# A change to a kernel

A Trainium2 kernel in Tile. Each change is traced through the code before it is run; then its result is given, and at the end why.

## The kernel

This version passes the check below.

~~~python
import math
from contextlib import ExitStack
import numpy as np
import concourse.bass as bass
import concourse.bacc as bacc
import concourse.tile as tile
from concourse import mybir
from concourse.bass_utils import run_bass_kernel_spmd
from concourse.masks import make_identity
from concourse._compat import with_exitstack
F32 = mybir.dt.float32
I32 = mybir.dt.int32
AF = mybir.ActivationFunctionType
ALU = mybir.AluOpType
AX = mybir.AxisListType
PSUM = bass.MemoryType.PSUM
P = 128
T = 256
H = 16
D = 8
BT = 4
BLK = BT * P
E0, FF = 8, 512
E1 = 15
HID = 384
EPS = 1e-5
NEG = -1e30
ROWS = ("b_v0", "b_c", "gamma", "beta", "b_v3", "b_proj", "b_router", "b_r2")
def row_a(m):
    return 8 * ((m + 1) % 4)
def tables(nb):
    f = np.float32
    p = np.arange(P)
    strip, inner = p // 32, p % 32
    own = np.stack([(inner // 8) == m for m in range(4)], 1).astype(f)
    first = np.stack([inner == row_a(m) for m in range(4)], 1).astype(f)
    second = np.stack([inner == row_a(m) + 1 for m in range(4)], 1).astype(f)
    scale = f(1.0 / math.sqrt(D))
    t = {}
    freqs = (f(1.0) / f(10000.0) ** (np.arange(0, D, 2, dtype=f) / f(D))).astype(f)
    ang = np.arange(T, dtype=f)[:, None] * freqs[None, :]
    pair = (p % D) // 2
    t["cos"] = np.cos(ang).astype(f)[:, pair].T
    t["sin"] = np.sin(ang).astype(f)[:, pair].T * np.where(p % 2 == 0, f(-1), f(1))[:, None]
    ang2 = np.arange(nb, dtype=f)[:, None] * freqs[None, :]
    which, sign = (p % D) % (D // 2), np.where(p % D < D // 2, f(1), f(-1))
    turn = (np.cos(ang2).astype(f)[:, which] + np.sin(ang2).astype(f)[:, which] * sign).T
    t["qmask"] = own * scale
    t["kmask"] = own
    t["qmask2"] = (turn[:, :, None] * own[:, None, :] * scale).reshape(P, nb * 4)
    t["kmask2"] = (turn[:, :, None] * own[:, None, :]).reshape(P, nb * 4)
    t["krow"] = first
    t["zero"] = np.zeros((P, 1), f)
    slope = np.stack([0.5 ** (4 * strip + m + 1) for m in range(4)], 1).astype(f)
    t["qrow3"] = second * slope
    pos = np.arange(T, dtype=f)
    t["krow3"] = (first[:, :, None] + second[:, :, None] * pos).reshape(P, 4 * T)
    tri = np.where(p[None, :] <= p[:, None], f(0), f(NEG))
    t["mask3"] = np.concatenate([tri, np.zeros((P, P), f), tri], 1)
    t["upper"] = (p[:, None] < p[None, :]).astype(f)
    t["pick8"] = np.broadcast_to(np.arange(E0, 0, -1, dtype=f), (P, E0))
    t["pick15"] = np.broadcast_to(np.arange(E1, 0, -1, dtype=f), (P, E1))
    at, n = {}, 0
    for k, v in t.items():
        at[k] = (n, n + v.shape[1])
        n += v.shape[1]
    return np.ascontiguousarray(np.concatenate(list(t.values()), 1), dtype=f), at
@with_exitstack
def four_layers(ctx: ExitStack, tc: tile.TileContext, a: dict, out: bass.AP, at: dict):
    nc = tc.nc
    V, S, G, PE = nc.vector, nc.scalar, nc.gpsimd, nc.tensor
    N = a["x"].shape[0]
    NT = N // P
    NBLK = N // BLK
    CAP = max(math.ceil(N * 2 * 1.25 / E0), 1)
    const = ctx.enter_context(tc.tile_pool(name="const", bufs=1))
    wts = ctx.enter_context(tc.tile_pool(name="wts", bufs=1))
    work = ctx.enter_context(tc.tile_pool(name="work", bufs=2))
    small = ctx.enter_context(tc.tile_pool(name="small", bufs=3))
    ps = ctx.enter_context(tc.tile_pool(name="ps", bufs=1, space=PSUM))
    def bank(tag, bufs, name):
        return ps.tile([P, BLK], F32, tag=tag, bufs=bufs, name=name)
    def mm_bank(name):
        return bank("mm", 2, name)
    def po_bank(name):
        return bank("po", 1, name)
    def tr_bank(name):
        return bank("tr", 1, name)
    xb = [const.tile([P, BT, P], F32, tag=f"x{i}", name=f"x{i}") for i in range(NBLK)]
    def load_x(i):
        nc.sync.dma_start(
            xb[i], a["x"][i * BLK : (i + 1) * BLK, :].rearrange("(t p) d -> p t d", p=P)
        )
    def load(name, shape=None, src=None, dtype=F32, tag=None):
        src = a[name] if src is None else src
        t = wts.tile(list(shape or src.shape), dtype, tag=tag or name, name=name)
        nc.sync.dma_start(t, src)
        return t
    for i in range(NBLK):
        load_x(i)
    tab = load("tables")
    def c(name):
        return tab[:, at[name][0] : at[name][1]]
    cols = load("cols")
    rows_w = a["rows"].shape[1]
    rows = load("rows", (P, rows_w), a["rows"].partition_broadcast(P))
    row = {}
    n = 0
    for name in ROWS:
        w = {"b_router": E1, "b_r2": E0}.get(name, P)
        row[name] = rows[:, n : n + w]
        n += w
    def load_moe(l):
        w1 = load(f"W1_{l}", (P, E0, FF), a[f"W1_{l}"].rearrange("e d f -> d e f"), tag="moe1")
        w2 = load(
            f"W2_{l}", (P, E0, FF // P, P), a[f"W2_{l}"].rearrange("e (c p) d -> p e c d", p=P), tag="moe2"
        )
        return w1, w2
    wr0 = load("Wr_0")
    wa0 = load("attn_0")
    moe = {0: load_moe(0)}
    wbc = load("bc_1")
    wr1 = load("router_1")
    sw = load("shared_1")
    ew1 = load("eW1", (P, E1, P), a["eW1"].rearrange("e d h -> d e h"))
    ew2 = load("eW2", (P, E1, P), a["eW2"].rearrange("e h d -> h e d"))
    eb1 = load("eb1")
    eb2 = load("eb2")
    wa2 = load("attn_2")
    wr2 = load("Wr_2")
    b1_2 = load("b1_2")
    b2_2 = load("b2_2")
    wa3 = load("attn_3")
    wproj = load("proj_3")
    ident = const.tile([P, P], F32, tag="ident", name="ident")
    make_identity(nc, ident)
    ones = const.tile([P, P], F32, tag="ones", name="ones")
    V.memset(ones, 1.0)
    eps = const.tile([P, 1], F32, tag="eps", name="eps")
    V.memset(eps, EPS)
    vaug = []
    for i in range(2):
        t = const.tile([P, BT, H, 32], F32, tag=f"vaug{i}", name=f"vaug{i}")
        G.memset(t, 0.0)
        G.memset(t[:, :, :, D : D + 1], 1.0)
        vaug.append(t)
    maxs = const.tile([P, 2, 4, P], F32, tag="maxs", name="maxs")
    G.memset(maxs, 0.0)
    def normalize(srcs, dst_of, name):
        n = len(srcs) * BT
        mv = small.tile([P, n, 2], F32, tag="mv", name=f"mv_{name}")
        for i, src in enumerate(srcs):
            st = small.tile([P, BT, 6], F32, tag="bnst", name=f"bnst_{name}_{i}")
            for t in range(BT):
                V.bn_stats(st[:, t, :], src[:, t, :])
                V.bn_aggr(mv[:, i * BT + t, :], st[:, t, :])
        sd = small.tile([P, n], F32, tag="sd", name=f"sd_{name}")
        S.activation(sd, mv[:, :, 1], AF.Sqrt, bias=eps)
        rs = small.tile([P, n], F32, tag="rstd", name=f"rstd_{name}")
        V.reciprocal(rs, sd)
        for i, src in enumerate(srcs):
            dst = dst_of(i)
            for t in range(BT):
                k = i * BT + t
                V.tensor_scalar(
                    dst[:, t, :], src[:, t, :], mv[:, k, 0:1], rs[:, k : k + 1], ALU.subtract, ALU.mult
                )
    xn, xT = {}, {}
    def pre_norm(l, blks):
        for i in blks:
            xn[i] = work.tile([P, BT, P], F32, tag="xn", bufs=4, name=f"xn{l}_{i}")
        normalize([xb[i] for i in blks], lambda k: xn[blks[k]], f"{l}_{blks[0]}")
        for i in blks:
            tr = tr_bank(f"trx{l}_{i}")
            for t in range(BT):
                PE.transpose(tr[:, t * P : (t + 1) * P], xn[i][:, t, :], ident)
            xT[i] = work.tile([P, BLK], F32, tag="xT", bufs=8, name=f"xT{l}_{i}")
            S.copy(xT[i], tr)
    def route(l, n, ne, k, logits, bias, pick, gates):
        nm = f"{l}_{n}_{nc.next_id()}"
        def wide(tag):
            return small.tile([P, n, ne], F32, tag=tag, bufs=2 if tag == "cur" else 1, name=f"{tag}_{nm}")
        def thin(tag):
            return small.tile([P, n], F32, tag=tag, bufs=2, name=f"{tag}_{nm}")
        def over(x):
            return x.unsqueeze(2).to_broadcast([P, n, ne])
        def along(x):
            return x.unsqueeze(1).to_broadcast([P, n, ne])
        lg = wide("lg")
        if bias is None:
            V.tensor_copy(lg, logits)
        else:
            V.tensor_tensor(lg, logits, along(bias), ALU.add)
        mx = thin("mx")
        V.tensor_reduce(mx, lg, AX.X, ALU.max)
        V.tensor_tensor(lg, lg, over(mx), ALU.subtract)
        S.activation(lg, lg, AF.Exp)
        sm = thin("sm")
        V.tensor_reduce(sm, lg, AX.X, ALU.add)
        rs = thin("rs")
        V.reciprocal(rs, sm)
        pr = wide("pr")
        V.tensor_tensor(pr, lg, over(rs), ALU.mult)
        cur, sel = pr, None
        for i in range(k):
            mx = thin("mx")
            V.tensor_reduce(mx, cur, AX.X, ALU.max)
            key = wide("lg")
            V.tensor_tensor(key, cur, over(mx), ALU.is_equal)
            V.tensor_tensor(key, key, along(pick), ALU.mult)
            mk = thin("mk")
            V.tensor_reduce(mk, key, AX.X, ALU.max)
            hot = wide("hot")
            V.tensor_tensor(hot, key, over(mk), ALU.is_equal)
            if i < k - 1:
                nxt = wide("cur")
                V.scalar_tensor_tensor(nxt, hot, -2.0, cur, ALU.mult, ALU.add)
                cur = nxt
            if sel is None:
                sel = wide("sel")
                V.tensor_copy(sel, hot)
            else:
                V.tensor_tensor(sel, sel, hot, ALU.add)
        V.tensor_tensor(gates, pr, sel, ALU.mult)
    def capacity(g):
        def wide(name):
            return work.tile([P, E0, NT], F32, tag="hT", bufs=6, name=name)
        def over(x):
            return x.unsqueeze(2).to_broadcast([P, E0, NT])
        def total(x, name):
            part = small.tile([P, E0], F32, tag="cap_part", name=f"part_{name}")
            V.tensor_reduce(part, x, AX.X, ALU.add)
            tot = po_bank(f"tot_{name}")
            PE.matmul(tot[:, :E0], ones, part, start=True, stop=True)
            return tot[:, :E0]
        thr = const.tile([P, E0], I32, tag="cap_thr", name="cap_thr")
        V.memset(thr, 0)
        cmp = wide("cap_cmp")
        for bit in range(29, -1, -1):
            cand = small.tile([P, E0], I32, tag="cap_cand", name=f"cand{bit}")
            V.tensor_scalar(cand, thr, 1 << bit, None, ALU.bitwise_or)
            V.tensor_tensor(cmp, g, over(cand.bitcast(F32)), ALU.is_ge)
            tot = total(cmp, f"b{bit}")
            hit = small.tile([P, E0], I32, tag="cap_hit", name=f"hit{bit}")
            V.tensor_scalar(hit, tot, float(CAP), None, ALU.is_ge)
            V.scalar_tensor_tensor(thr, hit, bit, thr, ALU.logical_shift_left, ALU.bitwise_or)
        tf = over(thr.bitcast(F32))
        above = wide("cap_above")
        V.tensor_tensor(above, g, tf, ALU.is_gt)
        V.tensor_tensor(cmp, g, tf, ALU.is_equal)
        room = const.tile([P, E0], F32, tag="cap_room", name="cap_room")
        V.tensor_scalar(room, total(above, "above"), -1.0, float(CAP), ALU.mult, ALU.add)
        flat = cmp.rearrange("p e t -> p (e t)")
        sums = po_bank("cap_sums")
        PE.matmul(sums[:, : E0 * NT], ones, flat, start=True, stop=True)
        keep = wide("cap_keep")
        V.memset(keep, 1.0)
        V.memset(keep[:, :, 0:1], 0.0)
        run = wide("cap_run")
        runf = run.rearrange("p e t -> p (e t)")
        V.tensor_tensor_scan(
            runf, keep.rearrange("p e t -> p (e t)"), sums[:, : E0 * NT], 0.0, ALU.mult, ALU.add
        )
        V.tensor_tensor(runf, runf, sums[:, : E0 * NT], ALU.subtract)
        own = po_bank("cap_own")
        PE.matmul(own[:, : E0 * NT], c("upper"), flat, start=True, stop=True)
        V.tensor_tensor(runf, runf, own[:, : E0 * NT], ALU.add)
        V.tensor_tensor(run, run, over(room), ALU.is_lt)
        V.tensor_tensor(run, run, cmp, ALU.mult)
        V.tensor_tensor(run, run, above, ALU.add)
        V.tensor_tensor(g, g, run, ALU.mult)
    def project(w, i, name):
        pq = mm_bank(name)
        PE.matmul(pq, w, xT[i], start=True, stop=True)
        return pq
    def qk_block(l, i):
        got = []
        for s in range(2):
            f = work.tile([P, BLK], F32, tag=f"qk{s}", name=f"qk{s}_{l}_{i}")
            if l == 0:
                u = work.tile([P, BLK], F32, tag="rope", bufs=1, name=f"rope{s}_{i}")
                for k, (dst, ang) in enumerate(((f, "cos"), (u, "sin"))):
                    pq = project(wa0[:, (2 * s + k) * P : (2 * s + k + 1) * P], i, f"pqk{s}{k}_{i}")
                    V.scalar_tensor_tensor(
                        dst.rearrange("p (b t) -> p b t", t=T),
                        pq.rearrange("p (b t) -> p b t", t=T),
                        cols[:, 2 * s + k : 2 * s + k + 1],
                        c(ang).unsqueeze(1).to_broadcast([P, BLK // T, T]),
                        ALU.add,
                        ALU.mult,
                    )
                G.tensor_tensor(f, f, u, ALU.add)
            else:
                w = wa2 if l == 2 else wa3
                pq = project(w[:, s * P : (s + 1) * P], i, f"pqk{s}_{l}_{i}")
                if l == 2:
                    S.copy(f, pq)
                else:
                    S.activation(f, pq, AF.Identity, bias=cols[:, 4 + s : 5 + s])
            got.append(f)
        return got
    def values(l, i):
        w = {0: wa0[:, 4 * P : 5 * P], 2: wa2[:, 2 * P : 3 * P], 3: wa3[:, 2 * P : 3 * P]}[l]
        pv = mm_bank(f"pv{l}_{i}")
        for t in range(BT):
            PE.matmul(pv[:, t * P : (t + 1) * P], xT[i][:, t * P : (t + 1) * P], w, start=True, stop=True)
        va = vaug[i % 2]
        src = pv.rearrange("p (t h d) -> p t h d", t=BT, h=H)
        dst = va[:, :, :, 0:D]
        if l == 2:
            V.tensor_copy(dst, src)
        else:
            b = row[f"b_v{l}"].rearrange("p (h d) -> p h d", d=D)
            V.tensor_tensor(dst, src, b.unsqueeze(1).to_broadcast([P, BT, H, D]), ALU.add)
        return va
    def attention(l, i):
        qf, kf = qk_block(l, i)
        va = values(l, i)
        causal = l == 3
        if causal:
            G.tensor_tensor(
                xb[i], xb[i], row["b_proj"].unsqueeze(1).to_broadcast([P, BT, P]), ALU.add
            )
        for bb in range(BLK // T):
            b = i * (BLK // T) + bb
            nm = f"{l}_{b}"
            tk = slice(bb * T, (bb + 1) * T)
            q0 = work.tile([P, 4, T], F32, tag="q0", name=f"q0_{nm}")
            ka = work.tile([P, 4, T], F32, tag="ka", name=f"ka_{nm}")
            qm = c("qmask2")[:, b * 4 : b * 4 + 4] if l == 2 else c("qmask")
            km = c("kmask2")[:, b * 4 : b * 4 + 4] if l == 2 else c("kmask")
            for m in range(4):
                qrow = c("qrow3")[:, m : m + 1] if causal else c("zero")
                G.tensor_scalar(q0[:, m, :], qf[:, tk], qm[:, m : m + 1], qrow, ALU.mult, ALU.add)
                if causal:
                    V.scalar_tensor_tensor(
                        ka[:, m, :], kf[:, tk], km[:, m : m + 1],
                        c("krow3")[:, m * T : (m + 1) * T], ALU.mult, ALU.add,
                    )
                else:
                    G.tensor_scalar(
                        ka[:, m, :], kf[:, tk], km[:, m : m + 1], c("krow")[:, m : m + 1], ALU.mult, ALU.add
                    )
            mx = maxs
            qa = work.tile([P, 4, T], F32, tag="qa", bufs=1, name=f"qa_{nm}")
            for m in range(4):
                for j in range(4):
                    st = slice(32 * j, 32 * j + 32)
                    at_col = 32 * j + row_a(m)
                    s1 = bank("s", 3, f"s1_{nm}_{m}{j}")
                    if not causal:
                        for q in range(2):
                            PE.matmul(
                                s1[:, q * T : (q + 1) * T], q0[st, m, q * P : (q + 1) * P], ka[st, m, :],
                                start=True, stop=True,
                            )
                        V.tensor_reduce(
                            mx[:, :, m, at_col], s1.rearrange("p (q k) -> p q k", q=2), AX.X, ALU.max
                        )
                    else:
                        PE.matmul(s1[:, 0:P], q0[st, m, 0:P], ka[st, m, 0:P], start=True, stop=True)
                        PE.matmul(s1[:, P : P + T], q0[st, m, P:T], ka[st, m, :], start=True, stop=True)
                        for q, (lo, hi) in enumerate(((0, P), (P, P + T))):
                            junk = work.tile([P, T], F32, tag="junk", name=f"junk_{nm}_{m}{j}{q}")
                            V.tensor_tensor_reduce(
                                junk[:, : hi - lo], s1[:, lo:hi], c("mask3")[:, lo:hi], 1.0, -3e38,
                                ALU.add, ALU.max, mx[:, q, m, at_col : at_col + 1],
                            )
                if m % 2:
                    tr = tr_bank(f"trm_{nm}_{m}")
                    for k in range(2):
                        for q in range(2):
                            PE.transpose(
                                tr[:, k * T + q * P : k * T + (q + 1) * P], mx[:, q, m - 1 + k, :], ident
                            )
                    V.tensor_tensor(
                        qa[:, m - 1 : m + 1, :].rearrange("p m t -> p (m t)"),
                        q0[:, m - 1 : m + 1, :].rearrange("p m t -> p (m t)"),
                        tr, ALU.subtract,
                    )
            y = work.tile([P, 2, P], F32, tag="y", name=f"y_{nm}")
            for m in range(4):
                pr = []
                for j in range(4):
                    st = slice(32 * j, 32 * j + 32)
                    s2 = bank("s", 3, f"s2_{nm}_{m}{j}")
                    w = P + T if causal else 2 * T
                    PE.matmul(s2[:, 0:T], ka[st, m, 0:P], qa[st, m, :], start=True, stop=True)
                    PE.matmul(
                        s2[:, T:w], ka[st, m, P:T], qa[st, m, 2 * T - w :], start=True, stop=True
                    )
                    e = work.tile([P, 2 * T], F32, tag="e", bufs=5, name=f"e_{nm}_{m}{j}")
                    S.activation(e[:, :w], s2[:, :w], AF.Exp)
                    if causal:
                        dg = e.rearrange("p (g k) -> p g k", g=2)[:, :, 0:P]
                        G.affine_select(
                            dg, dg, pattern=[[0, 2], [1, P]], compare_op=ALU.is_ge, fill=0.0,
                            base=0, channel_multiplier=-1,
                        )
                    pr.append(e)
                av = bank("av", 1, f"av_{nm}_{m}")
                for k in range(2):
                    for j in range(4):
                        w0 = P if causal and k else 0
                        PE.matmul(
                            av[32 * j : 32 * j + 32, w0:T],
                            va[:, 2 * bb + k, 4 * j + m, :],
                            pr[j][:, k * T : k * T + T - w0],
                            start=k == 0, stop=k == 1,
                        )
                avs = work.tile([P, T], F32, tag="avs", name=f"avs_{nm}_{m}")
                V.tensor_copy(avs, av[:, :T])
                tr = tr_bank(f"tra_{nm}_{m}")
                for q in range(2):
                    PE.transpose(tr[:, q * P : (q + 1) * P], avs[:, q * P : (q + 1) * P], ident)
                t4 = tr[:, :T].rearrange("p (q j d) -> p q j d", q=2, d=32)
                rc = small.tile([P, 2, 4, 1], F32, tag="rc", name=f"rc_{nm}_{m}")
                V.reciprocal(rc, t4[:, :, :, D : D + 1])
                V.tensor_tensor(
                    y.rearrange("p q (j f) -> p q j f", f=32)[:, :, :, 8 * m : 8 * m + 8],
                    t4[:, :, :, 0:D], rc.to_broadcast([P, 2, 4, D]), ALU.mult,
                )
            xs = xb[i][:, 2 * bb : 2 * bb + 2, :]
            if not causal:
                G.tensor_tensor(xs, xs, y, ALU.add)
            else:
                tr = tr_bank(f"try_{nm}")
                for q in range(2):
                    PE.transpose(tr[:, q * P : (q + 1) * P], y[:, q, :], ident)
                yT = work.tile([P, T], F32, tag="yT", name=f"yT_{nm}")
                S.copy(yT, tr[:, :T])
                po = po_bank(f"poy_{nm}")
                for q in range(2):
                    PE.matmul(po[:, q * P : (q + 1) * P], yT[:, q * P : (q + 1) * P], wproj, start=True, stop=True)
                V.tensor_tensor(xs, xs, po[:, :T].rearrange("p (q d) -> p q d", q=2), ALU.add)
    def logits_of(i, w, ne, po, at_tile):
        for t in range(BT):
            k = at_tile + t
            PE.matmul(po[:, k * ne : (k + 1) * ne], xT[i][:, t * P : (t + 1) * P], w, start=True, stop=True)
    def add_gated(i, po, gate):
        for t in range(BT):
            V.scalar_tensor_tensor(
                xb[i][:, t, :], po[:, t * P : (t + 1) * P], gate(t), xb[i][:, t, :], ALU.mult, ALU.add
            )
    def experts(l, i, w1, w2, bias, gate):
        nf = FF // P
        for e in range(E0):
            hs = []
            for f in range(nf):
                hT = work.tile([P, BLK], F32, tag="hT", bufs=6, name=f"hT{l}_{i}_{e}{f}")
                hs.append(hT)
                ph = mm_bank(f"ph{l}_{i}_{e}{f}")
                PE.matmul(ph, w1[:, e, f * P : (f + 1) * P], xT[i], start=True, stop=True)
                if bias is None:
                    S.activation(hT, ph, AF.Relu)
                else:
                    S.activation(hT, ph, AF.Relu, bias=bias[:, e * nf + f : e * nf + f + 1])
            po = po_bank(f"po{l}_{i}_{e}")
            for t in range(BT):
                for f in range(nf):
                    PE.matmul(
                        po[:, t * P : (t + 1) * P], hs[f][:, t * P : (t + 1) * P], w2[:, e, f, :],
                        start=f == 0, stop=f == nf - 1,
                    )
            add_gated(i, po, lambda t: gate(e, t))
    def gates_T(l, i, g, ne):
        tr = tr_bank(f"trg{l}_{i}")
        for t in range(BT):
            PE.transpose(tr[:ne, t * P : (t + 1) * P], g[:, t, :], ident)
        gT = work.tile([ne, BLK], F32, tag="gT", bufs=1, name=f"gT{l}_{i}")
        V.tensor_copy(gT, tr[:ne, :])
        return gT
    def add_rows(i, po):
        xf = xb[i].rearrange("p t d -> p (t d)")
        V.tensor_tensor(xf, xf, po, ALU.add)
    g0 = const.tile([P, E0, NT], F32, tag="g0", name="g0")
    lg0 = bank("av", 1, "lg0")
    for i in range(0, NBLK, 2):
        blks = list(range(i, min(i + 2, NBLK)))
        pre_norm(0, blks)
        for k in blks:
            logits_of(k, wr0, E0, lg0, k * BT)
    route(
        0, NT, E0, 2, lg0[:, : NT * E0].rearrange("p (t e) -> p t e", e=E0), None, c("pick8"),
        g0.rearrange("p e t -> p t e"),
    )
    capacity(g0)
    for i in range(NBLK):
        attention(0, i)
        experts(0, i, *moe[0], None, lambda e, t, i=i: g0[:, e, i * BT + t : i * BT + t + 1])
    lam = const.tile([P, 3], F32, tag="lam", name="lam")
    S.activation(lam[:, 0:1], cols[:, 6:7], AF.Exp, scale=-1.0)
    V.tensor_scalar(lam[:, 0:1], lam[:, 0:1], 1.0, None, ALU.add)
    V.reciprocal(lam[:, 0:1], lam[:, 0:1])
    V.tensor_scalar(lam[:, 1:2], lam[:, 0:1], -1.0, 1.0, ALU.mult, ALU.add)
    V.tensor_tensor(lam[:, 2:3], lam[:, 1:2], cols[:, 7:8], ALU.mult)
    decay = const.tile([P, BLK], F32, tag="decay", name="decay")
    V.memset(decay, 1.0)
    V.tensor_scalar(decay, decay, lam[:, 0:1], None, ALU.mult)
    V.memset(decay.rearrange("p (b t) -> p b t", t=T)[:, :, 0:1], 0.0)
    def recurrence(blks):
        zs = {}
        for i in blks:
            pb = mm_bank(f"pb_{i}")
            PE.matmul(pb, wbc[:, 0:P], xT[i], start=True, stop=True)
            v = work.tile([P, BLK], F32, tag="qk0", name=f"v1_{i}")
            S.activation(v, pb, AF.Identity, bias=lam[:, 2:3], scale=lam[:, 1:2])
            h = work.tile([P, BLK], F32, tag="qk1", name=f"h1_{i}")
            V.tensor_tensor_scan(h, decay, v, 0.0, ALU.mult, ALU.add)
            po = po_bank(f"po1_{i}")
            for t in range(BT):
                PE.matmul(
                    po[:, t * P : (t + 1) * P], h[:, t * P : (t + 1) * P], wbc[:, P : 2 * P],
                    start=True, stop=True,
                )
            z = zs[i] = work.tile([P, BT, P], F32, tag="z", bufs=2, name=f"z_{i}")
            V.tensor_tensor(z, xn[i], po.rearrange("p (t d) -> p t d", t=BT), ALU.add)
            G.tensor_tensor(z, z, row["b_c"].unsqueeze(1).to_broadcast([P, BT, P]), ALU.add)
        normalize([zs[i] for i in blks], lambda k: zs[blks[k]], f"z_{blks[0]}")
        for i in blks:
            z = zs[i]
            G.tensor_tensor(z, z, row["gamma"].unsqueeze(1).to_broadcast([P, BT, P]), ALU.mult)
            G.tensor_tensor(z, z, row["beta"].unsqueeze(1).to_broadcast([P, BT, P]), ALU.add)
            G.tensor_tensor(xb[i], xb[i], z, ALU.add)
    def experts_1(i):
        lg = po_bank(f"lg1_{i}")
        logits_of(i, wr1, E1, lg, 0)
        cw = small.tile([P, BT, E1 + 1], F32, tag="cw", name=f"cw_{i}")
        V.memset(cw[:, :, E1 : E1 + 1], 1.0)
        route(
            1, BT, E1, 3, lg[:, : BT * E1].rearrange("p (t e) -> p t e", e=E1), row["b_router"],
            c("pick15"), cw[:, :, 0:E1],
        )
        cT = gates_T(1, i, cw, E1 + 1)
        for e in range(-1, E1):
            w1 = sw[:, 0:P] if e < 0 else ew1[:, e, :]
            w2 = sw[:, P : 2 * P] if e < 0 else ew2[:, e, :]
            b1 = cols[:, 8:9] if e < 0 else eb1[:, e : e + 1]
            ph = mm_bank(f"ph1_{i}_{e}")
            PE.matmul(ph, w1, xT[i], start=True, stop=True)
            hT = work.tile([P, BLK], F32, tag="hT", bufs=6, name=f"h1T_{i}_{e}")
            S.activation(hT, ph, AF.Relu, bias=b1)
            po = po_bank(f"po1_{i}_{e}")
            for t in range(BT):
                s = slice(t * P, (t + 1) * P)
                PE.matmul(po[:, s], hT[:, s], w2, start=True, stop=e >= 0)
                if e < 0:
                    PE.matmul(po[:, s], cT[:, s], eb2, start=False, stop=True)
            if e < 0:
                add_rows(i, po)
            else:
                add_gated(i, po, lambda t: cw[:, t, e : e + 1])
    for i in range(0, NBLK, 2):
        blks = list(range(i, min(i + 2, NBLK)))
        pre_norm(1, blks)
        recurrence(blks)
        for k in blks:
            experts_1(k)
    moe[2] = load_moe(2)
    for i in range(0, NBLK, 2):
        blks = list(range(i, min(i + 2, NBLK)))
        pre_norm(2, blks)
        for k in blks:
            attention(2, k)
            lg = po_bank(f"lg2_{k}")
            logits_of(k, wr2, E0, lg, 0)
            g = small.tile([P, BT, E0], F32, tag="g2", name=f"g2_{k}")
            route(
                2, BT, E0, 1, lg[:, : BT * E0].rearrange("p (t e) -> p t e", e=E0), row["b_r2"],
                c("pick8"), g,
            )
            gT = gates_T(2, k, g, E0)
            po = po_bank(f"pb2_{k}")
            for t in range(BT):
                s = slice(t * P, (t + 1) * P)
                PE.matmul(po[:, s], gT[:, s], b2_2, start=True, stop=True)
            add_rows(k, po)
            experts(2, k, *moe[2], b1_2, lambda e, t, g=g: g[:, t, e : e + 1])
    w3i = load("ffn_3", dtype=I32, tag="eW1")
    w3 = wts.tile([P, 3, HID], F32, tag="eW2", name="w3")
    V.tensor_scalar(w3, w3i.rearrange("p (s h) -> p s h", s=3), float(np.float32(1.0 / 127.0)), None, ALU.mult)
    nh = HID // P
    def gated(i):
        hs = []
        for f in range(nh):
            s = slice(f * P, (f + 1) * P)
            pg = project(w3[:, 0, s], i, f"pg_{i}_{f}")
            g = work.tile([P, BLK], F32, tag="hT", bufs=6, name=f"g3_{i}_{f}")
            S.activation(g, pg, AF.Silu)
            pu = project(w3[:, 1, s], i, f"pu_{i}_{f}")
            h = work.tile([P, BLK], F32, tag="hT", bufs=6, name=f"h3_{i}_{f}")
            V.tensor_tensor(h, pu, g, ALU.mult)
            hs.append(h)
        po = po_bank(f"po3_{i}")
        for t in range(BT):
            s = slice(t * P, (t + 1) * P)
            for f in range(nh):
                PE.matmul(po[:, s], hs[f][:, s], w3[:, 2, f * P : (f + 1) * P], start=f == 0, stop=f == nh - 1)
        add_rows(i, po)
    for i in range(0, NBLK, 2):
        blks = list(range(i, min(i + 2, NBLK)))
        pre_norm(3, blks)
        for k in blks:
            attention(3, k)
            gated(k)
            nc.sync.dma_start(
                out[k * BLK : (k + 1) * BLK, :].rearrange("(t p) d -> p t d", p=P), xb[k]
            )
def layout(i):
    cat, asc = np.concatenate, np.ascontiguousarray
    nb = i["L0_attn_x"].shape[0]
    swap = np.arange(P) ^ 1
    w, b = i["L0_attn_W_qkv"], i["L0_attn_b_qkv"]
    q, k, v = w[:P], w[P : 2 * P], w[2 * P :]
    bq, bk, bv = b[:P], b[P : 2 * P], b[2 * P :]
    b3 = i["L3_attn_b_attn"]
    a = {
        "x": i["L0_attn_x"].reshape(nb * T, P),
        "tables": tables(nb)[0],
        "cols": np.stack(
            [bq, bq[swap], bk, bk[swap], b3[:P], b3[P : 2 * P], i["L1_attn_log_lambda_raw"],
             i["L1_attn_bb"], i["L1_ffn_sb1"]], 1,
        ),
        "rows": cat(
            [bv, i["L1_attn_bc"], i["L1_attn_gamma"], i["L1_attn_beta"], b3[2 * P :], i["L3_attn_b_proj"],
             i["L1_ffn_router_b"], i["L2_ffn_br"]]
        )[None, :],
        "Wr_0": i["L0_ffn_Wr"],
        "attn_0": cat([q, q[swap], k, k[swap], v], 0).T,
        "W1_0": i["L0_ffn_W1"],
        "W2_0": i["L0_ffn_W2"],
        "bc_1": cat([i["L1_attn_Wb"], i["L1_attn_Wc"]], 0).T,
        "router_1": i["L1_ffn_router_W"],
        "shared_1": cat([i["L1_ffn_sW1"], i["L1_ffn_sW2"]], 1),
        "eW1": i["L1_ffn_eW1"],
        "eW2": i["L1_ffn_eW2"],
        "eb1": i["L1_ffn_eb1"].T,
        "eb2": cat([i["L1_ffn_eb2"], i["L1_ffn_sb2"][None, :]], 0),
        "attn_2": cat([i["L2_attn_Wq"], i["L2_attn_Wk"], i["L2_attn_Wv"]], 0).T,
        "Wr_2": i["L2_ffn_Wr"],
        "W1_2": i["L2_ffn_W1"],
        "b1_2": i["L2_ffn_b1"].reshape(E0 * FF // P, P).T,
        "W2_2": i["L2_ffn_W2"],
        "b2_2": i["L2_ffn_b2"],
        "attn_3": i["L3_attn_W_attn"],
        "proj_3": i["L3_attn_W_proj"],
        "ffn_3": cat(
            [i["L3_ffn_w_gate"].T, i["L3_ffn_w_up"].T,
             i["L3_ffn_w_down"].T.reshape(HID // P, P, P).transpose(1, 0, 2).reshape(P, HID)], 1,
        ),
    }
    return {n: asc(x) for n, x in a.items()}
def kernel(**inputs):
    inputs = {n: np.asarray(x) for n, x in inputs.items()}
    shape = inputs["L0_attn_x"].shape
    nc = bacc.Bacc("TRN2", target_bir_lowering=False, num_devices=1)
    arrays, args = {}, {}
    for name, x in layout(inputs).items():
        arrays[f"in_{name}"] = x
        args[name] = nc.dram_tensor(f"in_{name}", x.shape, mybir.dt.from_np(x.dtype), kind="ExternalInput").ap()
    out = nc.dram_tensor("out_0", (shape[0] * T, P), F32, kind="ExternalOutput").ap()
    with tile.TileContext(nc) as tc:
        four_layers(tc, args, out, tables(shape[0])[1])
    r = run_bass_kernel_spmd(nc, [arrays], core_ids=[0])
    return r.results[0]["out_0"].reshape(shape)
~~~

## The check

Each version is built for the chip and then run in the instruction-level simulator with its race detector on. The run must end, and the outputs must be finite and agree with the reference within bounds. A version can fail by a data race, a semaphore race, a deadlock, NaN or inf, wrong values, a read of memory that it has not written, or a refusal by the build. The simulator fills memory that was never written with NaN and refuses most reads of bytes that still belong to an earlier tile. Tile gives a tile its slot at its first write; tiles of one tag take their slots in the order in which the code first writes them, while other ready work may be reordered; a deadlock over slots is found when the kernel is built.

## Change 1, to the kernel above

~~~diff
--- before.py
+++ after.py
@@ -344,28 +344,29 @@
             mx = maxs
             qa = work.tile([P, 4, T], F32, tag="qa", bufs=1, name=f"qa_{nm}")
             for m in range(4):
+                s1 = [bank("s", 4, f"s1_{nm}_{m}{j}") for j in range(4)]
+                for q in range(2):
+                    for j in range(4):
+                        st = slice(32 * j, 32 * j + 32)
+                        lo = q * P if causal else q * T
+                        w = P if causal and q == 0 else T
+                        PE.matmul(
+                            s1[j][:, lo : lo + w], q0[st, m, q * P : (q + 1) * P], ka[st, m, 0:w],
+                            start=True, stop=True,
+                        )
                 for j in range(4):
-                    st = slice(32 * j, 32 * j + 32)
                     at_col = 32 * j + row_a(m)
-                    s1 = bank("s", 3, f"s1_{nm}_{m}{j}")
                     if not causal:
-                        for q in range(2):
-                            PE.matmul(
-                                s1[:, q * T : (q + 1) * T], q0[st, m, q * P : (q + 1) * P], ka[st, m, :],
-                                start=True, stop=True,
-                            )
                         V.tensor_reduce(
-                            mx[:, :, m, at_col], s1.rearrange("p (q k) -> p q k", q=2), AX.X, ALU.max
+                            mx[:, :, m, at_col], s1[j].rearrange("p (q k) -> p q k", q=2), AX.X, ALU.max
                         )
-                    else:
-                        PE.matmul(s1[:, 0:P], q0[st, m, 0:P], ka[st, m, 0:P], start=True, stop=True)
-                        PE.matmul(s1[:, P : P + T], q0[st, m, P:T], ka[st, m, :], start=True, stop=True)
-                        for q, (lo, hi) in enumerate(((0, P), (P, P + T))):
-                            junk = work.tile([P, T], F32, tag="junk", name=f"junk_{nm}_{m}{j}{q}")
-                            V.tensor_tensor_reduce(
-                                junk[:, : hi - lo], s1[:, lo:hi], c("mask3")[:, lo:hi], 1.0, -3e38,
-                                ALU.add, ALU.max, mx[:, q, m, at_col : at_col + 1],
-                            )
+                        continue
+                    for q, (lo, hi) in enumerate(((0, P), (P, P + T))):
+                        junk = work.tile([P, T], F32, tag="junk", name=f"junk_{nm}_{m}{j}{q}")
+                        V.tensor_tensor_reduce(
+                            junk[:, : hi - lo], s1[j][:, lo:hi], c("mask3")[:, lo:hi], 1.0, -3e38,
+                            ALU.add, ALU.max, mx[:, q, m, at_col : at_col + 1],
+                        )
                 if m % 2:
                     tr = tr_bank(f"trm_{nm}_{m}")
                     for k in range(2):
@@ -381,16 +382,18 @@
             y = work.tile([P, 2, P], F32, tag="y", name=f"y_{nm}")
             for m in range(4):
                 pr = []
+                s2 = [bank("s", 4, f"s2_{nm}_{m}{j}") for j in range(4)]
+                w = P + T if causal else 2 * T
+                for k in range(2):
+                    for j in range(4):
+                        st = slice(32 * j, 32 * j + 32)
+                        PE.matmul(
+                            s2[j][:, k * T : w if k else T], ka[st, m, k * P : (k + 1) * P],
+                            qa[st, m, 2 * T - w if k else 0 :], start=True, stop=True,
+                        )
                 for j in range(4):
-                    st = slice(32 * j, 32 * j + 32)
-                    s2 = bank("s", 3, f"s2_{nm}_{m}{j}")
-                    w = P + T if causal else 2 * T
-                    PE.matmul(s2[:, 0:T], ka[st, m, 0:P], qa[st, m, :], start=True, stop=True)
-                    PE.matmul(
-                        s2[:, T:w], ka[st, m, P:T], qa[st, m, 2 * T - w :], start=True, stop=True
-                    )
                     e = work.tile([P, 2 * T], F32, tag="e", bufs=5, name=f"e_{nm}_{m}{j}")
-                    S.activation(e[:, :w], s2[:, :w], AF.Exp)
+                    S.activation(e[:, :w], s2[j][:, :w], AF.Exp)
                     if causal:
                         dg = e.rearrange("p (g k) -> p g k", g=2)[:, :, 0:P]
                         G.affine_select(
@@ -398,7 +401,7 @@
                             base=0, channel_multiplier=-1,
                         )
                     pr.append(e)
-                av = bank("av", 1, f"av_{nm}_{m}")
+                av = tr_bank(f"av_{nm}_{m}")
                 for k in range(2):
                     for j in range(4):
                         w0 = P if causal and k else 0
@@ -474,7 +477,7 @@
         xf = xb[i].rearrange("p t d -> p (t d)")
         V.tensor_tensor(xf, xf, po, ALU.add)
     g0 = const.tile([P, E0, NT], F32, tag="g0", name="g0")
-    lg0 = bank("av", 1, "lg0")
+    lg0 = tr_bank("lg0")
     for i in range(0, NBLK, 2):
         blks = list(range(i, min(i + 2, NBLK)))
         pre_norm(0, blks)
~~~

### Trace

1. The diff in order, with no judgement yet.
 - Score hunk: four `s1` tiles per `m`, tag "s" bufs 4 (was 3), loop order q then j. The reductions follow in a second j loop.
 - Probability hunk: four `s2` tiles per `m`, same tag, loop order k then j, then `S.activation(e[:, :w], s2[j][:, :w], AF.Exp)`.
 - `av` moves from tag "av" (bufs 1) to `tr_bank`, tag "tr", bufs 1.
 - `lg0` moves from tag "av" to `tr_bank("lg0")`, tag "tr", bufs 1.

2. PSUM total. Every `bank` is [P, 512] fp32, which is 2 KiB per partition or one bank. Before: mm 2 + po 1 + tr 1 + s 3 + av 1 = 8. After: mm 2 + po 1 + tr 1 + s 4 = 8, since no remaining line uses tag "av". The Trainium skill's PSUM page gives 8 banks per partition, so the pool fits exactly.

3. Are the s1 operands the same? Not causal, q=0: `lo = 0`, w = 256, output 0:256, rhs `ka[st, m, 0:256]`. With q=1: lo = 256, output 256:512. This equals the old `s1[:, q * T : (q + 1) * T]` with the whole of ka. Causal, q=0: lo=0, w=128, output 0:128. Causal, q=1: lo=128, w=256, output 128:384, which is the old `P : P + T`. The reductions read 0:128 and 128:384, all written. For lhsT, `q0[st, m, q * P : (q + 1) * P]` gives 0:128 and 128:256 as before. This closes with equal ranges.

4. Do neighbouring matmuls from different row tiles collide in PSUM? For j=0..3, `st` starts at 0, 32, 64, 96, so these are four row tiles running next to each other. The skill's PSUM page warns that different row tiles must not access one bank at the same time. Here `s1[j]` is a separate tile of its own bank for each j, and four are live in four slots. The second q returns to the same bank only from the same row tile j. The same holds for `s2[j]`. No shared bank arises.

5. Can four live s tiles stall? The first writes for m=0 are s1[0], s1[1], s1[2], s1[3], filling slots 0..3. For m=1, the first write of s1[0] waits for the release of the earlier s1[0], whose last reader is the reduction for j=0. Of this batch's score matmuls, that reduction needs only the q=0 and q=1 matmuls of m=0, which are issued earlier. The s2 tiles work likewise: their last reader is the Exp, and `e` has 5 slots for 4 live plus one. The e of the next m waits for the av matmuls of the current m. Those need a tr slot, taken up below. No cycle arises in tag "s" itself.

6. s2 operands. For k=0: `s2[j][:, 0:T]`, lhsT `ka[st, m, 0:P]`, rhs `qa[st, m, 0:]`, 256 columns. For k=1 not causal: w=512, output 256:512, rhs from 0. For k=1 causal: w=384, output 256:384, rhs from 2*256-384 = 128, 128 columns. Counts match, and the Exp reads 0:w, fully written.

7. `av` under tag "tr". Order within the pair: trm for m=1, trm for m=3, then per m: av, then tra. `trm` is read by the subtract into qa and released. `av` is written by eight matmuls and read by `V.tensor_copy(avs, av[:, :T])`, its last reader. Then `tra` takes the slot, its transposes read avs, and reciprocal and multiply read it. Does av need anything that needs a later tr tile? Its operands are va and pr, which come from vaug and from s2/Exp; s2 needs qa, which needs only the trm tiles. So av ends before tra begins. In the causal case `try` comes after the last tra. Only overlap is lost here. The accumulation starts with `start=k == 0` over each 32-partition strip, and stale bits from transposes are cleared by that start per quadrant. This closes.

8. `lg0` under tag "tr": is its lifetime as short? The lines are
 `lg0 = tr_bank("lg0")`, then per pair of blocks `pre_norm(0, blks)` and `logits_of(k, wr0, E0, lg0, k * BT)`, and after the loop `route(0, NT, E0, 2, lg0[:, : NT * E0]...)`.
 First trip, i=0: pre_norm takes the tr slot for trx0_0 and then trx0_1, and each is released by `S.copy(xT[i], tr)`. Then logits_of writes lg0 columns 0:32 and 32:64, and lg0 gets the one tr slot at that first write.
 Second trip, i=2: pre_norm calls `tr_bank("trx0_2")`, whose first write is a transpose. It needs the one slot, held by lg0 until lg0's last accessor.

9. Who releases lg0? The last accessor is the `V.tensor_copy(lg, logits)` in route, since bias is None. That copy reads all NT*E0 columns, including those for blocks 2 and 3. These columns are written by logits_of from xT[2] and xT[3]. xT[2] is `S.copy(xT[i], tr)` from trx0_2. So trx0_2 waits for lg0's release, the release waits for the copy, the copy waits for the block 2 logits, and those wait for trx0_2. That is a closed cycle over one slot.
 Can reordering avoid it? Tiles of one tag are first written in code order, so lg0 precedes trx0_2, and the logits for block 2 need trx0_2 in any order.

10. Does the loop make a second trip? It does when NBLK = N/512 exceeds 2, that is, more than four batches. The input sizes are not printed. Layer 0 keeps one xT per block alive until attention and experts, and the tag has `bufs=8`; the loop steps in pairs with `min(i + 2, NBLK)`. Both point to more than two blocks. With two or fewer, the cycle would not arise, since route would follow the only trip. In the earlier code lg0 sat in its own tag "av", unused until attention, so trx0_2 had a free slot.

11. Weighing. The score, probability and av rewrites close with equal ranges, separate banks and short lifetimes. The fault met first is the slot cycle between lg0 and trx0_2 on the single "tr" bank. It holds on every schedule for more than two blocks, and such a cycle is found when the kernel is built. The forecast is a deadlock, with the unprinted block count as the remaining doubt.

Verdict before the run: it deadlocks (chance of passing: 5 in 100).

### Result

The version deadlocked.

~~~text
DeadlockException: Deadlock detected!
Tile cw_3_8136 (needed by I-8137, InstMemset from kernel.py::532) is waiting for a slot of tag 'cw' of pool 'small' (bufs=3); all of that tag's slots are held by cw_0_7208, cw_1_7480, cw_2_7864.
Tile trx0_2_233 (needed by I-234, InstMatmult from kernel.py::176) is waiting for a slot of tag 'tr' of pool 'ps' (bufs=1); all of that tag's slots are held by lg0_144.
Tile xn0_6_310 (needed by I-335, InstTensorScalarPtr from kernel.py::165) is waiting for a slot of tag 'xn' of pool 'work' (bufs=4); all of that tag's slots are held by xn0_2_200, xn0_3_201, xn0_4_255, xn0_5_256.
Tile W1_2_9715 (needed by I-9716, InstDMACopy from kernel.py::97) is waiting for a slot of tag 'moe1' of pool 'wts' (bufs=1); all of that tag's slots are held by W1_0_96.
Tile W2_2_9717 (needed by I-9718, InstDMACopy from kernel.py::97) is waiting for a slot of tag 'moe2' of pool 'wts' (bufs=1); all of that tag's slots are held by W2_0_98.
Tile ffn_3_16531 (needed by I-16532, InstDMACopy from kernel.py::97) is waiting for a slot of tag 'eW1' of pool 'wts' (bufs=1); all of that tag's slots are held by eW1_106.
Tile ph0_0_02_1236 (needed by I-1237, InstMatmult from kernel.py::456) is waiting for a slot of tag 'mm' of pool 'ps' (bufs=2); all of that tag's slots are held by ph0_0_00_1228, ph0_0_01_1232.
If the tiles on a line above must be live at the same time, raise bufs= for their tag or give some of them another tag.
  line 665, in kernel: with tile.TileContext(nc) as tc:
~~~

## Trying a fix

Step 9 found this. The `tr` line names `trx0_2_233` waiting while `lg0_144` holds the only slot of pool `ps` (bufs=1). `xn0_6` confirms step 10's further trips. `lg0` needs another tag; `po` is unused until `capacity`, which already follows `route`.

~~~diff
--- before.py
+++ after.py
@@ -478,5 +478,5 @@
         V.tensor_tensor(xf, xf, po, ALU.add)
     g0 = const.tile([P, E0, NT], F32, tag="g0", name="g0")
-    lg0 = tr_bank("lg0")
+    lg0 = po_bank("lg0")
     for i in range(0, NBLK, 2):
         blks = list(range(i, min(i + 2, NBLK)))
~~~

`trx0_2` now needs only the copy of `trx0_1` before it, so the logits and `route` can finish. The first `po` tile after `lg0` is in `capacity`, whose input already depends on `route`, so no new cycle arises. PSUM stays at mm 2, po 1, tr 1, s 4, eight banks. The remaining risk is a fault in the regrouped attention matmuls or in `av` on `tr` that the build stop hid. Chance of passing: 91 in 100.

The patched version passed the check.

The patched version passed, so the slot cycle is gone and the regrouped matmuls pass together with `av` on `tr`; no run tested those hunks alone, and the patched version was not run on a chip. The patch cures the fault and gives up only the change's placement of `lg0`. Tag "s", first used in attention, was another place. "the only slot of pool `ps`" is false: it is tag 'tr' that has one slot. `trx0_2` "needs only the copy" holds for its slot; its transposes also read `xn[2]`.

## Why change 1 failed

A tile keeps its slot from its first write to its last access, and tiles of one tag are first written in code order. Both rules rest on the check's text and the build's message. A tile that is filled over a whole loop therefore cannot share a one-slot tag with tiles that later trips of that loop write, when its later fills need those tiles. Here the block 2 logits need `xT[2]`, which is copied from `trx0_2`. In the starting kernel `bank("av", 1, "lg0")` protected the loop, because "av" was next used in attention.

On a chip. The build stops while the instructions are being ordered, so no program exists and nothing reaches a chip.

The trace in hindsight. Steps 8 and 9 decided it, and the message bears them out. Step 10 left the block count open, as input sizes are not printed; the tile `xn0_6_310` settles that there are at least seven blocks. Step 5 is loose on `e`: with five slots, the first `e` of the next `m` takes a slot that the current `m` does not hold, and only the later ones wait for the current `av` matmuls. Its finding of no cycle is unaffected. Step 7's claim on `av` under "tr" is supported by the patched version, which keeps `tr_bank(f"av_{nm}_{m}")` and passes.

To carry over. When a tile that is filled across a whole loop moves to another tag, look for tiles of that tag that are first written after its own first write and that its remaining writes or reads depend on. If the tag has no slot for them beside the long-lived tile, as with bufs=1, the build deadlocks.
